# A change to a kernel

A Trainium2 kernel in raw Bass. Each change is traced through the code before it is run; then its result is given, and at the end why.

## The inputs

From the reference program:

~~~python
kernel_name = 'mk_perceiver_d4_seqx_r4_c9b012'
~~~

The reference program's inputs, by name, type and shape:

~~~text
x: float32 [32, 32, 256]
ctx_768: float32 [32, 257, 192]
L0_xattn_Wq: float32 [256, 256]
L0_xattn_bq: float32 [256]
L0_xattn_Wk: float32 [192, 256]
L0_xattn_bk: float32 [256]
L0_xattn_Wv: float32 [192, 256]
L0_xattn_bv: float32 [256]
L0_xattn_Wo: float32 [256, 256]
L0_xattn_bo: float32 [256]
L0_attn_Wq: float32 [256, 256]
L0_attn_Wk: float32 [256, 256]
L0_attn_Wv: float32 [256, 256]
L0_attn_Wo: float32 [256, 256]
L0_attn_Wqp: float32 [256, 256]
L0_attn_Wkp: float32 [256, 256]
L0_attn_lambda_raw: float32 [16]
L0_ffn_gate_w: float32 [256, 8]
L0_ffn_gate_b: float32 [8]
L0_ffn_w1: float32 [8, 256, 1024]
L0_ffn_b1: float32 [8, 1024]
L0_ffn_w2: float32 [8, 1024, 256]
L0_ffn_b2: float32 [8, 256]
L1_xattn_Wq: float32 [256, 256]
L1_xattn_bq: float32 [256]
L1_xattn_Wk: float32 [192, 256]
L1_xattn_bk: float32 [256]
L1_xattn_Wv: float32 [192, 256]
L1_xattn_bv: float32 [256]
L1_xattn_Wo: float32 [256, 256]
L1_xattn_bo: float32 [256]
L1_attn_w_qkv: float32 [256, 768]
L1_attn_w_out: float32 [256, 256]
L1_attn_b_out: float32 [256]
L1_attn_gamma: float32 [256]
L1_attn_beta: float32 [256]
L1_ffn_gate: float32 [256, 16]
L1_ffn_W1: float32 [16, 256, 512]
L1_ffn_b1: float32 [16, 512]
L1_ffn_W2: float32 [16, 512, 256]
L1_ffn_b2: float32 [16, 256]
L2_xattn_Wq: float32 [256, 512]
L2_xattn_Wk: float32 [192, 512]
L2_xattn_Wv: float32 [192, 512]
L2_xattn_Wo: float32 [512, 256]
L2_xattn_bo: float32 [256]
L2_attn_attention_mask: int32 [4, 512]
L2_attn_ln_attn_g: float32 [256]
L2_attn_ln_attn_b: float32 [256]
L2_attn_Wq: float32 [256, 256]
L2_attn_bq: float32 [256]
L2_attn_Wk: float32 [256, 256]
L2_attn_bk: float32 [256]
L2_attn_Wv: float32 [256, 256]
L2_attn_bv: float32 [256]
L2_attn_ln_conv_g: float32 [256]
L2_attn_ln_conv_b: float32 [256]
L2_attn_conv_w: float32 [256, 64, 4]
L2_attn_conv_b: float32 [256]
L2_attn_ln_boom_g: float32 [256]
L2_attn_ln_boom_b: float32 [256]
L2_attn_Wb: float32 [1024, 256]
L2_attn_bb: float32 [1024]
L2_attn_Wu: float32 [256, 1024]
L2_attn_bu: float32 [256]
L2_ffn_Wr: float32 [256, 8]
L2_ffn_br: float32 [8]
L2_ffn_W1: float32 [8, 256, 256]
L2_ffn_b1: float32 [8, 256]
L2_ffn_W2: float32 [8, 256, 256]
L2_ffn_b2: float32 [8, 256]
L3_xattn_Wq: float32 [256, 256]
L3_xattn_bq: float32 [256]
L3_xattn_Wk: float32 [192, 256]
L3_xattn_bk: float32 [256]
L3_xattn_Wv: float32 [192, 256]
L3_xattn_bv: float32 [256]
L3_attn_Wq: float32 [256, 16, 16]
L3_attn_Wk: float32 [256, 16, 16]
L3_attn_Wv: float32 [256, 16, 16]
L3_attn_Wout: float32 [16, 16, 256]
L3_ffn_qw: float32 [256, 256]
L3_ffn_qb: float32 [256]
L3_ffn_kw: float32 [256, 64]
L3_ffn_kb: float32 [64]
L3_ffn_vw: float32 [256, 64]
L3_ffn_vb: float32 [64]
L3_ffn_ow: float32 [256, 256]
L3_ffn_ob: float32 [256]
L3_ffn_gate_w: float32 [256, 8]
L3_ffn_w1: float32 [8, 256, 512]
L3_ffn_w2: float32 [8, 512, 256]
L3_ffn_norm1_w: float32 [256]
L3_ffn_norm2_w: float32 [256]
~~~

## The kernel

This version passes the check below. Parts that the changes do not touch are left out, as marked.

~~~python
from collections import namedtuple
from contextlib import ExitStack, contextmanager, nullcontext
import numpy as np
import concourse.bass as bass
from concourse import mybir
F32, F32R = mybir.dt.float32, mybir.dt.float32r
ALU = mybir.AluOpType
ACT = mybir.ActivationFunctionType
AX = mybir.AxisListType
ds = bass.ds
P = 128
B, S, D = 32, 32, 256
# ... lines 13 to 16 left out
LK, DK = 257, 192
LP = LK + LK % 2
BANK = 512
# ... lines 20 to 26 left out
def constants():
# ... lines 28 to 30 left out
    out["ident"] = np.eye(P, dtype=f)
# ... lines 32 to 46 left out
    out["spare"] = (np.arange(most_blocks(16, 3))[None, :] * P + p[:, None] + 1 - first_result()).astype(f)
# ... lines 48 to 55 left out
def chunks(w):
    k = -(-w.shape[0] // P) * P
    w = np.concatenate([w, np.zeros((k - w.shape[0],) + w.shape[1:], w.dtype)]) if k != w.shape[0] else w
# ... lines 59 to 73 left out
def wo_rows(w, ng, hd):
    w = w.reshape(ng, 4, hd, -1).transpose(0, 2, 1, 3).reshape(ng * hd, 4, -1)
    return np.concatenate([w, np.zeros((P - ng * hd,) + w.shape[1:], w.dtype)]) if ng * hd < P else w
def conv_blocks(w):
    g = w.shape[1]
    out = np.zeros((P, DC, w.shape[2], P), w.dtype)
# ... lines 80 to 84 left out
def packs(i):
# ... lines 86 to 127 left out
    def moe(gate, bias, b1, b2, tiled=True):
# ... lines 129 to 131 left out
        if b1 is not None:
            f.append(("b1", b1.reshape(b1.shape[0], -1, P).transpose(2, 0, 1)))
            b2 = np.tile(b2, (NT if tiled else 1, 1))
            f.append(("b2", np.concatenate([b2, np.zeros((P - b2.shape[0], D), b2.dtype)])))
# ... lines 136 to 147 left out
    pass
@contextmanager
def stage(k, names):
    k.stages += 1
    sems = {n: k.nc.alloc_semaphore(name=f"{n}_{k.stages}") for n in names.split()}
    clear_retired(k)
    with k.nc.Block() as block:
        yield block, namedtuple("Semaphores", sems)(**sems)
    k.retired = list(sems.values())
def clear_retired(k):
    if k.retired:
        k.nc.clear_and_free_semaphores(k.retired)
    k.retired = []
@contextmanager
def buffers(k, dtype=F32, **shapes):
    with ExitStack() as ctx:
        k.buffers += 1
        made = {n: ctx.enter_context(k.nc.sbuf_tensor(f"{n}_{k.buffers}", list(s), dtype)) for n, s in shapes.items()}
        yield namedtuple("Buffers", made)(**made)
def fetch_weights(k, sp):
    i = k.fetched
    if i < min(k.fetch_to, len(k.order)):
        k.fetched += 1
        name = k.order[i]
        width = held(k.fields[name])
        sp.dma_start(k.store[:, i % 2, 0:width], k.packed[name][:, 0:width]).then_inc(k.weights_loaded[i % 2], 16)
FIELDS = "wq wk wv wo bq bk bv bo wqp wkp lam gamma gamma2 beta conv cb g1 b1 g2 b2 g3 b3 gate gb"
FAR = ("ctx_turned", "ctx_rows", "ctx_tails")
Weights = namedtuple("Weights", "at " + FIELDS, defaults=[None] * len(FIELDS.split()))
def held(fields):
    return sum(int(np.prod(shape[1:])) for field, shape in fields if field not in FAR)
def weights(k, name):
    i = k.order.index(name)
    views, at = {}, 0
    for field, shape in k.fields[name]:
        if field in FAR:
            continue
        n = int(np.prod(shape[1:]))
        v = k.store[:, i % 2, at:at + n]
        if len(shape) == 3:
            v = v.rearrange("p (a b) -> p a b", a=shape[1])
        if len(shape) == 4:
            v = v.rearrange("p (a b c) -> p a b c", a=shape[1], b=shape[2])
        views[field] = v
        at += n
    return Weights(at=(k.weights_loaded[i % 2], 16 * (i // 2 + 1)), **views)
def place(k, name, wanted):
    at = 0
    for field, shape in k.fields[name]:
        n = int(np.prod(shape[1:]))
# ... lines 198 to 203 stand in the diff
def load_inputs(k):
    nc = k.nc
    with stage(k, "x_loaded0 x_loaded1 x_loaded2 x_loaded3 consts_loaded noted") as (block, s):
        x_loaded = [s.x_loaded0, s.x_loaded1, s.x_loaded2, s.x_loaded3]
        @block.sync
        def _(sp):
            for pair in range(NT // 2):
                sp.dma_start(k.x[:, 2 * pair:2 * pair + 2, :], k.in_x[:, 2 * pair:2 * pair + 2, :]).then_inc(x_loaded[pair], 16)
            sp.dma_start(k.consts[:], k.in_const).then_inc(s.consts_loaded, 16)
            fetch_weights(k, sp)
            sp.wait_ge(s.consts_loaded, 16)
        @block.scalar
        def _(act):
            act.wait_ge(s.consts_loaded, 16)
            nc.scalar.activation(k.warm[:], k.eps[:, 0:1], ACT.Sqrt)
        @block.vector
        def _(dve):
            for t in range(NT):
                dve.wait_ge(x_loaded[t // 2], 16)
                nc.vector.bn_stats(k.stats[:, t, :], k.x[:, t, :]).then_inc(s.noted, 1)
            for t in range(NT):
                dve.wait_ge(s.noted, t + 1)
                nc.vector.bn_aggr(k.mv[:, t, :], k.stats[:, t, :])
def load_early(k, sp, s, early, ahead=()):
    for dst, src, done in ahead:
        sp.dma_start(dst, src).then_inc(done, 16)
    for dst, src in early:
        sp.dma_start(dst, src).then_inc(s.early_loaded, 16)
    fetch_weights(k, sp)
    if early:
        sp.wait_ge(s.early_loaded, 16 * len(early))
def prepare(k, src, z, ht=None, padded=None, jobs=(), token_major=(), gain=None, shift=None, w_at=None,
            early=(), clear_early=None, fold=None, ahead=(), known=False, once=False, logits=None):
    nc = k.nc
    HT = NT // 2
    HI, LO = 0, 1
    TERMS = ((HI, HI), (HI, LO), (LO, HI))
    ws = [w for _, w, _, _ in jobs] + [w for _, w, _ in token_major]
    starts = [sum(w.shape[2] for w in ws[:n]) for n in range(len(ws) + 1)]
    units = [("channel", n, dst, bias, scale, m) for n, (dst, w, bias, scale) in enumerate(jobs)
             for m in range(w.shape[2] // P)]
    units += [("token", len(jobs) + n, dst, r_, None, q) for n, (dst, w, r_) in enumerate(token_major) for q in range(2)]
    owner = ["act" if n % 2 == 0 and (u[3] is None or (u[0] == "channel" and u[4] == 1.0)) else "dve"
             for n, u in enumerate(units)]
    total = {e: owner.count(e) for e in ("act", "dve")}
    rank = [owner[:n].count(owner[n]) for n in range(len(units))]
    BANKS = 4
    names = ("stats_done aggr_done std_done rstd_done norm_done turned x_gained x_hi x_lo w_hi w_split product_done first_std first_rstd ht_c0 ht_c1 logits_done logits_taken "
             "taken_act taken_dve early_loaded early_cleared folded")
    with stage(k, names) as (block, s), ExitStack() as ctx:
# ... lines 254 to 256 left out
        if logits is not None:
            l = ctx.enter_context(buffers(k, logits=[logits.shape[2], T]))
        if ws and gain is not None:
            f = ctx.enter_context(buffers(k, x=[P, DC, T]))
        def turned_tiles(half, c):
            bank = k.ps[:, 2 * half + c, :]
            if padded is None:
                return ht[:, c, half * 512:(half + 1) * 512], bank
            return padded[:, c, half * 16:(half + 1) * 16, :], bank.rearrange("p (b s) -> p b s", s=S)
        def taken(n, half):
            return (s.taken_act if owner[n] == "act" else s.taken_dve, half * total[owner[n]] + rank[n] + 1)
        def view(unit, half):
            kind, _, dst, _, _, at = units[unit]
            bank = k.ps[:, 4 + (half * len(units) + unit) % BANKS, :]
            if kind == "channel":
                return dst[:, at, half * 512:(half + 1) * 512], bank
            tile = half * HT + 2 * at
            return dst[:, tile:tile + 2, :, 0:16], bank.rearrange("p (t h d) -> p t h d", t=2, d=16)
# ... lines 275 to 278 left out
        def _(pe):
            def turn(half):
                for t in range(HT):
                    pe.wait_ge(s.norm_done, half * HT + t + 1)
                    for c in range(DC):
                        mm = nc.tensor.transpose(k.ps[:, 2 * half + c, t * P:(t + 1) * P],
                                                 z[:, half * HT + t, c * P:(c + 1) * P], k.ident)
                mm.then_inc(s.turned, 1)
            def product(half, n):
# ... lines 288 to 295 left out
                bank = k.ps[:, 4 + turn_ % BANKS, :]
                if kind == "channel":
                    col = starts[wi] + at * P
                    for i, (p1, p2) in enumerate(TERMS):
                        for c in range(DC):
                            mm = nc.tensor.matmul(bank, r.w[:, p1, c, col:col + P],
                                                  r.x[:, p2, c, half * 512:(half + 1) * 512],
                                                  start=i == 0 and c == 0, stop=i == 2 and c == DC - 1)
                else:
                    for t in range(2):
                        tok = (half * HT + 2 * at + t) * P
                        for i, (p1, p2) in enumerate(TERMS):
                            for c in range(DC):
                                mm = nc.tensor.matmul(bank[:, t * D:(t + 1) * D], r.x[:, p1, c, tok:tok + P],
# ... lines 310 to 312 left out
            if fold:
                first, second, bias = fold[0:3]
                n = second.shape[2]
# ... lines 316 to 337 left out
            if logits is not None:
                E = logits.shape[2]
# ... lines 340 to 347 left out
                for t in range(NT):
                    pe.wait_ge(s.logits_taken, t // HT + 1)
                    nc.tensor.transpose(k.ps[:, 6, t * E:(t + 1) * E], l.logits[:, t * P:(t + 1) * P], k.ident[0:E, 0:E])
        @block.scalar
        def _(act):
# ... lines 353 to 409 left out
            if fold:
                product, offset, scale = fold[3:6]
                n = product.shape[2]
# ... lines 413 to 427 left out
            if logits is not None:
                for half in range(2):
                    tokens = slice(half * 512, (half + 1) * 512)
                    act.wait_ge(s.logits_done, half + 1)
                    nc.scalar.copy(l.logits[:, tokens], k.ps[0:logits.shape[2], 4 + half, :]).then_inc(s.logits_taken, 1)
# ... lines 433 to 525 left out
def transpose_channels(k, src, dst, adds):
    nc = k.nc
    with stage(k, "turned added noted") as (block, s):
        @block.tensor
        def _(pe):
            for t in range(NT):
                for c in range(DC):
                    last = nc.tensor.transpose(k.ps[:, t // 2, (t % 2) * D + c * P:(t % 2) * D + (c + 1) * P],
                                               src[:, c, t * P:(t + 1) * P], k.ident)
# ... lines 535 to 555 left out
def cross_attention(k, w, qt, given, clamp=None):
    nc = k.nc
    KB, VB, OB, SB, TB = 0, 2, 3, 4, 0
# ... lines 559 to 563 left out
    with stage(k, names) as (block, s), \
# ... lines 565 to 568 left out
            buffers(k, F32R, w=[P, 2, 2, 2 * D], c=[P, 3, 2, LP], clo=[P, 3, LP]) as r:
# ... lines 570 to 595 left out
        def _(pe):
            def keys_values(m, par, ahead=True, masked=None, between=None):
# ... lines 598 to 602 left out
                for c in range(DC):
                    for t, (wp, cp) in enumerate(factors(m, slice(c * P, (c + 1) * P), slice(0, LP))):
                        last = nc.tensor.matmul(k.ps[:, KB + c, 0:LP], wp, cp, start=t == 0, stop=t == 4)
# ... lines 606 to 616 left out
            def scores(n, par):
                pe.wait_ge(s.keys_ready, n + 1)
                pe.wait_ge(s.spread_ready, n + 1)
                for r4 in range(4):
                    rows = slice(r4 * S, (r4 + 1) * S)
                    for c in range(DC):
                        last = nc.tensor.matmul(k.ps[c * 64:(c + 1) * 64, SB + r4, 0:LK], b.qx[rows, par, c, :, :],
                                                b.key[rows, par, c, :], start=True, stop=True, skip_group_check=True)
                last.then_inc(s.scores_done, 1)
            def turn_tails(group, gpar, last=False):
                pe.wait_ge(s.tails_ready, group * BT + BT)
                pe.wait_ge(s.values_ready, group * BT + BT + 2 if not last else B)
                nc.tensor.transpose(k.ps[:, VB, 0:P], b.tails[:, gpar, :], k.ident).then_inc(s.tails_turned, 1)
            def turn_probs(n, par, final):
                if not final:
                    pe.wait_ge(s.keys_ready, n + 2)
                for pair in range(2):
                    pe.wait_ge(s.probs_ready, 2 * n + pair + 1)
                    for half in range(2):
                        for r4 in range(2 * pair, 2 * pair + 2):
                            at = (2 * half + r4 % 2) * P
                            last = nc.tensor.transpose(k.ps[:, TB + pair, at:at + P], b.p[:, par, r4, half * P:(half + 1) * P],
                                                       k.ident)
# ... lines 640 to 643 left out
                    pe.wait_ge(s.turned_dve, group * BT + BT)
                    pe.wait_ge(s.tail_masked, group + 1)
                    pe.wait_ge(s.values_placed, group + 1)
                    if not first:
                        pe.wait_ge(s.y_added, group)
                for b_ in range(BT):
                    out = by_pair(k.ps[b_ * S:(b_ + 1) * S, OB, 0:16 * 17].rearrange("p (h d) -> p h d", d=17), c, e)
                    nc.tensor.matmul(out, b.own_tails[:, b_, c, e, :], by_pair(b.tail_values[:, gpar], c, e), start=True,
                                     stop=False, skip_group_check=True)
                for r4 in range(4):
                    h = c * 8 + 2 * r4 + e
                    for half in range(2):
                        for b_ in range(BT):
                            last = nc.tensor.matmul(k.ps[b_ * S:(b_ + 1) * S, OB, h * 17:(h + 1) * 17],
                                                    b.pt[:, gpar * BT + b_, half, r4, c, e, :],
                                                    b.val[:, gpar * BT + b_, half, h, :], start=False, stop=half == 1,
                                                    skip_group_check=True)
                if c == 1 and e == 1:
                    last.then_inc(s.pv_done, 1)
            def turn_outputs(group):
                pe.wait_ge(s.o_ready, group + 1)
                for c in range(DC):
                    last = nc.tensor.transpose(k.ps[:, OB, c * P:(c + 1) * P],
                                               b.o[:, c * 8:(c + 1) * 8, :].rearrange("p h d -> p (h d)"), k.ident)
                last.then_inc(s.ot_done, 1)
            def output_product(group):
                pe.wait_ge(s.ot_ready, group + 1)
                for c in range(DC):
                    last = nc.tensor.matmul(k.ps[:, OB, D:2 * D], b.ot[:, c, :], w.wo[:, c, :], start=c == 0, stop=c == DC - 1)
                last.then_inc(s.y_done, 1)
            def body(it, first, last):
                for gpar in range(2):
                    group = 2 * it + gpar
                    begin, end = first and gpar == 0, last and gpar == 1
                    for j in range(BT):
                        n = group * BT + j
                        final = end and j == BT - 1
                        parts = {} if begin else {1: (0, 1), 2: (2, 3)}
                        own = [(group - 1, 1 - gpar, part // 2, part % 2, first and gpar == 1) for part in parts.get(j, ())]
                        if not final:
                            keys_values(n + 1, (j + 1) % 2, not (begin and j == 0), group if j == 1 and not begin else None,
                                        own[0] if own else None)
                        if j == 3 and not begin:
                            turn_outputs(group - 1)
                        turn_probs(n, j % 2, final)
                        if j == 0 and not begin:
                            turn_tails(group - 1, 1 - gpar)
                        if not final:
                            scores(n + 1, (j + 1) % 2)
                        if own:
# ... lines 694 to 707 stand in the diff
            body(0, True, False)
            for it in range(1, NT // 2 - 1):
                body(it, False, False)
            body(NT // 2 - 1, False, True)
            turn_tails(NT - 1, 1, last=True)
            for part in range(4):
                probs_values(NT - 1, 1, part // 2, part % 2, False)
            turn_outputs(NT - 1)
            output_product(NT - 1)
        @block.scalar
        def _(act):
            def take_keys(n, par):
                act.wait_ge(s.keys_done, n + 1)
                for c in range(DC):
                    last = nc.scalar.activation(b.key[:, par, c, :], k.ps[:, KB + c, 0:LK], ACT.Identity, bias=w.bk[:, c:c + 1])
                last.then_inc(s.keys_ready, 1)
            def exponentials(n, par, first):
                if not first:
                    act.wait_ge(s.tails_ready, n - 1)
                for r4 in range(4):
                    if r4 % 2 == 0:
                        act.wait_ge(s.max_ready, 2 * n + 1 + r4 // 2)
                    score = b.sc[:, r4, :] if clamp else k.ps[:, SB + r4, 0:LK]
                    last = nc.scalar.activation(b.p[:, par, r4, :], score, ACT.Exp, bias=b.nmax[:, par, r4:r4 + 1])
                    if r4 % 2:
                        last.then_inc(s.probs_ready, 1)
                    if r4 == 1 and n + 1 < B:
                        take_keys(n + 1, 1 - par)
            def take_turned_outputs(group):
                act.wait_ge(s.ot_done, group + 1)
                nc.scalar.copy(b.ot[:].rearrange("p c q -> p (c q)"), k.ps[:, OB, 0:D]).then_inc(s.ot_ready, 1)
            def body(it, first, last):
                for gpar in range(2):
                    group = 2 * it + gpar
                    begin, end = first and gpar == 0, last and gpar == 1
                    for j in range(BT):
                        n = group * BT + j
                        final = end and j == BT - 1
                        if j == 3 and not begin:
                            take_turned_outputs(group - 1)
                        act.wait_ge(s.turned_done, 2 * n + 1)
                        nc.scalar.copy(b.pt[:, gpar * BT + j, :, 0:2].rearrange("p a r c e q -> p a (r c e q)"),
                                       k.ps[:, TB, :].rearrange("p (a n) -> p a n", a=2)).then_inc(s.turned_act, 1)
                        if not final:
                            exponentials(n + 1, (j + 1) % 2, begin and j == 0)
            act.wait_ge(*w.at)
            for u, part in ((0, w.wk), (1, w.wv)):
                nc.scalar.copy(r.w[:, 0, :, u * D:(u + 1) * D], part).then_inc(s.w_hi, 1)
            take_keys(0, 0)
            exponentials(0, 0, True)
# ... lines 758 to 824 left out
        def _(dve):
# ... lines 826 to 835 left out
            def maxima(n, par):
                dve.wait_ge(s.scores_done, n + 1)
                for half in range(2):
                    rs = slice(2 * half, 2 * half + 2)
                    score = k.ps[:, SB + rs.start:SB + rs.stop, 0:LK]
# ... lines 841 to 918 left out
def absorbed_attention(k, w, qt, given, rows):
# ... lines 920 to 922 left out
    SB, TB, CB, UB, QB, XB = 0, 2, 3, 4, 5, 7
# ... lines 924 to 927 left out
    with stage(k, names) as (block, s), \
# ... lines 929 to 931 left out
            buffers(k, F32R, q=[P, 2, 2, 2, BT, NH, S], c=[P, 2, 2, LP], clo=[P, 2, LP]) as r:
# ... lines 933 to 944 left out
        def _(pe):
# ... lines 946 to 957 left out
            def scores(n, par, gpar, j):
                pe.wait_ge(s.ctx_low, n + 1)
                pe.wait_ge(s.ctx_split, n + 1)
                for g in range(NG):
# ... lines 962 to 964 left out
                    for t, (qp, cp) in enumerate(factors):
                        last = nc.tensor.matmul(k.ps[:, SB + g, 0:LP], qp, cp, start=t == 0, stop=t == 4)
                last.then_inc(s.scores_done, 1)
            def turn_probs(n, par):
                pe.wait_ge(s.probs_ready, n + 1)
                for half in range(2):
                    for g in range(NG):
                        last = nc.tensor.transpose(k.ps[:, TB, half * 256 + g * P:half * 256 + (g + 1) * P],
                                                   b.p[:, par, g, half * P:(half + 1) * P], k.ident)
# ... lines 974 to 982 left out
                        last = nc.tensor.matmul(k.ps[:, UB, g * 256:g * 256 + DK], b.pt[:, par, half, g * P:(g + 1) * P],
                                                given.rows[:, par, half, :], start=half == 0, stop=half == 1)
                last.then_inc(s.u_done, 1)
            def turn_weighted(n, par, first):
                pe.wait_ge(s.u_added, n + 1)
                if not first:
                    pe.wait_ge(s.ut_ready, n)
                for c in range(2):
                    for g in range(NG):
                        last = nc.tensor.transpose(k.ps[:, CB, c * 256 + g * P:c * 256 + (g + 1) * P],
                                                   b.u[:, par, g, c * P:(c + 1) * P], k.ident)
                last.then_inc(s.u_turned, 1)
            def head_outputs(group, gpar, first):
                pe.wait_ge(s.ut_ready, (group + 1) * BT)
                if not first:
                    pe.wait_ge(s.v_ready, group)
                for pair in range(4):
                    for c in range(2):
                        for e in range(2):
                            h = 2 * pair + e
                            last = nc.tensor.matmul(k.ps[e * HD:(e + 1) * HD, XB, pair * P:(pair + 1) * P],
                                                    w.wv[:, c, h * HD:(h + 1) * HD], b.ut[:, gpar, c, :, h, :],
                                                    start=c == 0, stop=c == 1, skip_group_check=True)
                last.then_inc(s.v_done, 1)
            def output_product(group):
                pe.wait_ge(s.v_ready, group + 1)
                for c in range(4):
                    last = nc.tensor.matmul(k.ps[:, QB, 0:D], b.vo[:, c, :], w.wo[:, c, :], start=c == 0, stop=c == 3)
                last.then_inc(s.y_done, 1)
            def body(it, first, last):
                for gpar in range(2):
                    group = 2 * it + gpar
                    begin, end = first and gpar == 0, last and gpar == 1
                    for j in range(BT):
                        n = group * BT + j
                        final = end and j == BT - 1
                        turn_probs(n, j % 2)
                        if not final:
                            if j == BT - 1:
                                pe.wait_ge(s.q_ready, 2 * group + 4)
                            scores(n + 1, (j + 1) % 2, gpar if j < BT - 1 else 1 - gpar, (j + 1) % BT)
                        if not (begin and j == 0):
                            turn_weighted(n - 1, (j + 1) % 2, begin and j == 1)
                        weighted_context(n, j % 2, None if begin and j < 2 else 4 * it + 2 * gpar + j // 2, begin and j == 0)
                        if j < 2 and not end:
                            if j == 0 and not (first and gpar <= 1):
                                pe.wait_ge(s.y_added, group - 1)
                            absorbed_queries(group + 1, 1 - gpar, j)
                        if not begin:
                            if j == 2:
                                head_outputs(group - 1, 1 - gpar, first and gpar == 1)
# ... lines 1034 to 1043 stand in the diff
            body(NT // 2 - 1, False, True)
            turn_weighted(B - 1, 1, False)
            head_outputs(NT - 1, 1, False)
            output_product(NT - 1)
        @block.scalar
        def _(act):
            def exponentials(n, par):
                act.wait_ge(s.max_ready, n + 1)
                for g in range(NG):
                    last = nc.scalar.activation(b.p[:, par, g, :], k.ps[:, SB + g, 0:LK], ACT.Exp,
                                                bias=b.nmax[:, par, g:g + 1], accum_out=b.sums[:, par, g:g + 1])
                last.then_inc(s.probs_ready, 1)
            def take_turned_probs(n, par):
                act.wait_ge(s.turned, n + 1)
                nc.scalar.copy(b.pt[:, par].rearrange("p h q -> p (h q)"), k.ps[:, TB, :]).then_inc(s.pt_ready, 1)
            def take_weighted(n, par):
                act.wait_ge(s.u_done, n + 1)
                act.wait_ge(s.rsum_ready, n + 1)
                for g in range(NG):
                    last = nc.scalar.activation(b.u[:, par, g, 0:DK], k.ps[:, UB, g * 256:g * 256 + DK], ACT.Copy,
                                                scale=b.rsum[:, par, g:g + 1])
                last.then_inc(s.u_ready, 1)
            def take_turned(n, gpar, j):
                act.wait_ge(s.u_turned, n + 1)
                nc.scalar.copy(b.ut[:, gpar, :, j, :, :].rearrange("p c h q -> p c (h q)"),
                               k.ps[:, CB, :].rearrange("p (c q) -> p c q", c=2)).then_inc(s.ut_ready, 1)
            def take_queries(group, gpar, chunk):
                act.wait_ge(s.q_done, 2 * group + chunk + 1)
                for e in range(2):
                    last = nc.scalar.copy(r.q[:, gpar, HI, chunk, :, e:NH:2, :].rearrange("p b c q -> p c b q"),
                                          k.ps[:, QB + e, :].rearrange("p (c b q) -> p c b q", c=4, b=BT))
                last.then_inc(s.q_hi, 1)
            def body(it, first, last):
                for gpar in range(2):
                    group = 2 * it + gpar
                    begin, end = first and gpar == 0, last and gpar == 1
                    for j in range(BT):
                        n = group * BT + j
                        final = end and j == BT - 1
                        take_turned_probs(n, j % 2)
                        if not (begin and j == 0):
                            take_turned(n - 1, gpar if j else 1 - gpar, (j - 1) % BT)
                        if not final:
                            exponentials(n + 1, (j + 1) % 2)
                        take_weighted(n, j % 2)
                        if j < 2 and not end:
                            take_queries(group + 1, 1 - gpar, j)
            take_queries(0, 0, 0)
            take_queries(0, 0, 1)
            exponentials(0, 0)
            body(0, True, False)
# ... lines 1095 to 1128 left out
        def _(dve):
# ... lines 1130 to 1137 left out
            def maxima(n, par):
                dve.wait_ge(s.scores_done, n + 1)
                nc.vector.tensor_reduce(b.nmax[:, par, :], k.ps[:, SB:SB + NG, 0:LK], AX.X, ALU.max,
# ... lines 1141 to 1163 left out
            def take_outputs(group):
                dve.wait_ge(s.v_done, group + 1)
                nc.vector.tensor_copy(b.vo[:].rearrange("p c q -> p (c q)"), k.ps[:, XB, :]).then_inc(s.v_ready, 1)
# ... lines 1167 to 1220 left out
def self_attention(k, w, qt, kt, v, into, causal=False, relu=False, scale=0.25, more=(), after=None):
    nc = k.nc
    sets = [(qt, kt), *more]
    SB, TB, PB, OB, YB = 0, 4, 5, 6, 7
# ... lines 1225 to 1228 left out
    with stage(k, names) as (block, s), \
# ... lines 1230 to 1235 left out
        def score_banks():
            return k.ps[:, SB:SB + 4, 0:P].rearrange("p r (b l) -> p r b l", b=BT)
        @block.tensor
        def _(pe):
            def scores(i):
                for done in spread_by:
                    pe.wait_ge(done, i + 1)
                if causal:
                    for r in range(4):
                        rows = slice(r * S, (r + 1) * S)
                        for c in range(DC):
                            nc.tensor.matmul(k.ps[c * 64:(c + 1) * 64, SB + r, 0:P], k.same[rows, :],
                                             spread(k.causal[rows, :], BT, 1), start=True, stop=False, skip_group_check=True)
                for b_ in range(BT):
                    for m, (_, keys) in enumerate(sets):
                        for r in range(4):
                            rows = slice(r * S, (r + 1) * S)
                            for c in range(DC):
                                own = i * P + b_ * S
                                last = nc.tensor.matmul(k.ps[c * 64:(c + 1) * 64, SB + r, b_ * S:(b_ + 1) * S],
# ... lines 1256 to 1259 left out
            def turn_probs(i):
                pe.wait_ge(s.probs_ready, i + 1)
                for r in range(4):
                    last = nc.tensor.transpose(k.ps[:, TB, r * P:(r + 1) * P], b.p[:, r, :, :].rearrange("p b l -> p (b l)"),
                                               k.ident)
# ... lines 1265 to 1273 left out
            def turn_outputs(i):
                pe.wait_ge(s.o_ready, i + 1)
                for c in range(DC):
                    last = nc.tensor.transpose(k.ps[:, OB, c * P:(c + 1) * P],
                                               b.o[:, c * 8:(c + 1) * 8, :].rearrange("p h d -> p (h d)"), k.ident)
# ... lines 1279 to 1300 left out
            if after == "turned":
                for half in range(2):
                    for t in range(4):
                        pe.wait_ge(s.z_ready, half * 4 + t + 1)
                        for c in range(DC):
                            last = nc.tensor.transpose(k.ps[:, 2 * half + c, t * P:(t + 1) * P],
                                                       into[:, half * 4 + t, c * P:(c + 1) * P], k.ident)
# ... lines 1308 to 1455 left out
def phase_features(k, w, qk, ph, amp, sn, cs):
# ... lines 1457 to 1460 left out
    with stage(k, names) as (block, s), \
# ... lines 1462 to 1542 left out
        def _(pe):
# ... lines 1544 to 1552 left out
            for u in range(2):
                pe.wait_ge(s.spread_done, u + 1)
                for c in range(DC):
                    for half in range(2):
                        for t in range(4):
                            mm = nc.tensor.transpose(k.ps[:, 4 * u + 2 * c + half, t * P:(t + 1) * P],
                                                     roots(u)[:, (half * 4 + t) * DC + c, :], k.ident)
                        mm.then_inc(s.wide_done, 1)
def gate(k, w, n_exp, top, kind, comb, comb_t):
# ... lines 1562 to 1567 left out
    with stage(k, mm_name) as (block, s), \
# ... lines 1569 to 1571 left out
        def _(pe):
# ... lines 1573 to 1583 left out
            if comb_t is not None:
                pe.wait_ge(s.comb_ready, 1)
                for t in range(NT):
                    mm = nc.tensor.transpose(k.ps[0:E, 2 + t // 4, (t % 4) * P:(t % 4 + 1) * P], comb[:, t, :], k.ident)
# ... lines 1588 to 1864 left out
def mixture(k, w, n_exp, hid, top, kind, w1, w2, func, b1, into, finish=None):
# ... lines 1866 to 1872 left out
    XB, HB, YB, IB = 0, 2, 6, 2
# ... lines 1874 to 1876 left out
    with stage(k, names) as (block, s), \
# ... lines 1878 to 1888 left out
        w1_loaded, w2_loaded = [s.w1_loaded0, s.w1_loaded1], [s.w2_loaded0, s.w2_loaded1]
        b1_loaded, sent = [s.b1_loaded0, s.b1_loaded1], [s.sent0, s.sent1]
        x_loaded = [s.x_loaded0, s.x_loaded1, s.x_loaded2, s.x_loaded3]
        returned = [s.back0, s.back1, s.back2, s.back3, s.back4, s.back5, s.back6, s.back7]
        def hidden_bank(par, h):
            return k.ps[:, HB + (h % 4 if HC >= 4 else 2 * par + h), 0:P]
        def result_rows(t):
            return k.results[k.dump:k.dump + top * T, :].rearrange("(n t p) d -> p n t d", t=NT, p=P)[:, :, t, :]
        @block.sync
        def _(sp):
            def load_w1(n, par):
                e = sp.value_load(u.expert[0:1, ds(n, 1)], min_val=0, max_val=n_exp - 1)
                sp.dma_start(b.w1[:, par], w1[ds(e, 1)].rearrange("a p c n -> (a p) c n")).then_inc(w1_loaded[par], 16)
                if b1 is not None:
                    sp.dma_start(b.b1[:, par, :], b1[:, ds(e * HC, HC)]).then_inc(b1_loaded[par], 16)
                return e
            def load_w2(e, par):
                sp.dma_start(b.w2[:, par], w2[ds(e, 1)].rearrange("a p h d -> (a p) h d")).then_inc(w2_loaded[par], 16)
            def body(n, par):
                sp.wait_ge(s.g_ready, (n + 1) * HC)
                e = load_w1(n + 2, par)
                sp.wait_ge(s.y_done, n + 1)
                load_w2(e, par)
            sp.dma_start(k.rows.rearrange("(t p) d -> p t d", p=P), k.z[:]).then_inc(s.z_kept, 16)
            sp.wait_ge(s.experts_ready, 1)
            for par in range(2):
                e = load_w1(par, par)
                if par == 0:
                    sp.wait_ge(x_loaded[0], 16)
                load_w2(e, par)
            fetch_weights(k, sp)
            with sp.Fori(0, (NB - 2) // 2) as it:
                for par in range(2):
                    body(2 * it + par, par)
            for n in range((NB - 2) // 2 * 2, NB - 2):
                body(n, n % 2)
            sp.wait_ge(sent[0], 16 * ((NB + 1) // 2))
            sp.wait_ge(sent[1], 16 * (NB // 2))
            for t in range(0, NT, 2):
                sp.dma_start(b.back[:, t], result_rows(t)).then_inc(returned[t], 16)
            if finish is not None:
                for t in range(NT):
                    sp.wait_ge(s.finished, t + 1)
                    sp.dma_start(k.out[:, t], k.x[:, t]).then_inc(k.stored, 16)
                sp.wait_ge(k.stored, 16 * NT)
        @block.tensor
        def _(pe):
            if kind == "capacity":
                pe.wait_ge(*w.at)
                for t in range(NT):
                    for c in range(DC):
# ... lines 1940 to 1945 stand in the diff
            nc.tensor.matmul(k.ps[:, 7, 0:W], r_.ones[:], flat, start=True, stop=True)
            nc.tensor.matmul(k.ps[:, 1, 0:W], r_.before[:], flat, start=True, stop=False)
            for t in range(NT - 1):
# ... lines 1949 to 1954 stand in the diff
                    mm = nc.tensor.matmul(k.ps[:, IB, 0:NC], r_.hot[:, n, t, :], r_.ids[:, n, t, :], start=n == 0 and t == 0,
                                          stop=n == top - 1 and t == NT - 1)
            mm.then_inc(s.rows_done, 1)
            def turn(n, slot, turns):
                pe.wait_ge(x_loaded[slot], 16 * (turns + 1))
                for c in range(DC):
                    mm = nc.tensor.transpose(k.ps[:, XB + slot % 2, c * P:(c + 1) * P], b.x[:, slot, c * P:(c + 1) * P], k.ident)
                mm.then_inc(s.xt_done, 1)
            def hidden(n, par, turns, first):
                pe.wait_ge(w1_loaded[par], 16 * (turns + 1))
                pe.wait_ge(s.xt_ready, n + 1)
                for h in range(HC):
                    if not first or par * HC + h >= 4:
                        pe.wait_ge(s.g_ready, n * HC + h - 3)
                    for c in range(DC):
                        mm = nc.tensor.matmul(hidden_bank(par, h), b.w1[:, par, c, h * P:(h + 1) * P], b.xt[:, par, c, :],
                                              start=c == 0, stop=c == DC - 1)
                    mm.then_inc(s.h_done, 1)
            def outputs(n, par, turns, first):
                pe.wait_ge(w2_loaded[par], 16 * (turns + 1))
                if not first:
                    pe.wait_ge(s.y_ready, n - 1)
                for h in range(HC):
                    pe.wait_ge(s.g_ready, n * HC + h + 1)
                    mm = nc.tensor.matmul(k.ps[:, YB + par, 0:D], b.g[:, par, h, :], b.w2[:, par, h, :],
                                          start=h == 0, stop=h == HC - 1)
                mm.then_inc(s.y_done, 1)
            def body(n, slot, rounds, first=False, last=False):
                par, turns = slot % 2, 2 * rounds + slot // 2
                hidden(n, par, turns, first)
                if not last:
                    turn(n + 1, (slot + 1) % 4, rounds + (slot + 1) // 4)
                outputs(n, par, turns, first)
            def biases():
                for t in range(NT):
# ... lines 1990 to 1995 stand in the diff
                nc.tensor.transpose(k.ps[0:W, YB + 1, 0:P], f.comb[:].rearrange("p t e -> p (t e)"), k.ident).then_inc(s.comb_turned, 1)
            turn(0, 0, 0)
            if b1 is not None:
                pe.wait_ge(s.comb_spread, 1)
            for slot in range(4):
                body(slot, slot, 0, first=slot < 2)
            with pe.Fori(1, (NB - 1) // 4) as it:
                for slot in range(4):
                    body(4 * it + slot, slot, it)
            for n in range((NB - 1) // 4 * 4, NB):
                body(n, n % 4, n // 4, last=n == NB - 1)
            if b1 is not None:
                biases()
        @block.scalar
        def _(act):
            def body(n, par, turns):
                if b1 is not None:
                    act.wait_ge(b1_loaded[par], 16 * (turns + 1))
                for h in range(HC):
                    act.wait_ge(s.h_done, n * HC + h + 1)
                    if b1 is not None:
                        nc.scalar.activation(b.g[:, par, h, :], hidden_bank(par, h), func,
                                             bias=b.b1[:, par, h:h + 1]).then_inc(s.g_ready, 1)
                    else:
                        nc.scalar.activation(b.g[:, par, h, :], hidden_bank(par, h), func).then_inc(s.g_ready, 1)
            nc.scalar.copy(r_.ones[:], k.ones)
            nc.scalar.copy(r_.before[:], k.before).then_inc(s.rounded, 1)
            act.wait_ge(s.step, 1 if kind == "capacity" else 3)
            nc.scalar.activation(f.pr[:], f.l[:] if kind == "capacity" else f.pr[:], ACT.Exp,
                                 scale=-1.0 if kind == "capacity" else 1.0).then_inc(s.exp_done, 1)
            nc.scalar.activation(f.warm[:], k.ones[:, 0:1], func)
            with act.Fori(0, NB // 2) as it:
                for par in range(2):
                    body(2 * it + par, par, it)
            if NB % 2:
                body(NB - 1, 0, NB // 2)
            nc.scalar.activation(k.warm[:], k.eps[:, 0:1], ACT.Sqrt)
            act.wait_ge(sent[0], 16 * ((NB + 1) // 2))
            act.wait_ge(sent[1], 16 * (NB // 2))
            for t in range(1, NT, 2):
                act.dma_start(b.back[:, t], result_rows(t)).then_inc(returned[t], 16)
            if finish is not None:
                for t in range(NT):
                    act.wait_ge(s.summed, (t // 2 * 2) * top + 2 * top - 1 + t % 2)
                    if t:
                        act.wait_ge(s.squared, t)
                    nc.scalar.activation(fin.square[:], into[:, t, :], ACT.Square, scale=1.0 / 16,
                                         accum_out=fin.mean[:, t:t + 1]).then_inc(s.squared, 1)
                    if t % 4 == 3:
                        act.wait_ge(s.squared, t + 1)
# ... lines 2046 to 2066 left out
        def _(dve):
# ... lines 2068 to 2138 left out
            step(nc.vector.scalar_tensor_tensor(f.pads[:], k.ps[:, IB, 0:NB], 0.0, k.spare[:, 0:NB], ALU.is_equal, ALU.mult))
# ... lines 2140 to 2164 left out
            def take_turned(n, par):
                dve.wait_ge(s.xt_done, n + 1)
                nc.vector.tensor_copy(b.xt[:, par], k.ps[:, XB + par, 0:D].rearrange("p (c t) -> p c t", c=DC)).then_inc(s.xt_ready, 1)
# ... lines 2168 to 2187 left out
            for pair in range(0, NT, 2):
                if b1 is not None:
                    dve.wait_ge(s.bias_done, pair + 2)
                for n in range(top):
                    for t in (pair, pair + 1):
# ... lines 2193 to 2197 left out
                        if n == 0 and b1 is not None:
                            sofar = k.ps[:, HB + t // 2, t % 2 * D:(t % 2 + 1) * D]
# ... lines 2200 to 2224 left out
def convolve(k, w, hp, ct, twice, once):
    nc = k.nc
    taps = w.conv.shape[2]
# ... lines 2228 to 2249 left out
def pool_keys(k, q, key, v, into):
    nc = k.nc
    PAIRS = NT // 2
    with stage(k, "queries_averaged keys_ready keys_averaged values_ready added noted") as (block, s), \
# ... lines 2254 to 2270 left out
        def _(dve):
            def weigh(out, bank, a, pair):
                return nc.vector.tensor_tensor(out[:, 2 * pair:2 * pair + 2, :].rearrange("p t (h d) -> p t h d", d=16),
                                               k.ps[:, bank, :].rearrange("p (t h d) -> p t h d", t=2, d=16),
# ... lines 2275 to 2299 left out
def wide_cross_attention(k, w, ht, given, turned, rows):
    nc = k.nc
    SB, PB, UB, XB, OB, QB = 0, 1, 2, 3, 4, 5
# ... lines 2303 to 2305 left out
    with stage(k, names) as (block, s), \
# ... lines 2307 to 2323 left out
        def _(pe):
# ... lines 2325 to 2332 left out
            def scores(i):
# ... lines 2334 to 2339 left out
                for c, (q, ctx) in enumerate(((b.q0, given.c0), (b.q1, given.c1))):
                    for j in range(BT):
                        mm = nc.tensor.matmul(k.ps[j * S:(j + 1) * S, SB, 0:LK], q[:, i % 2, j * S:(j + 1) * S],
                                              ctx[:, slot, j, :], start=c == 0, stop=c == 1, skip_group_check=True)
                mm.then_inc(s.scores_done, 1)
            def turn_probs(i):
                pe.wait_ge(s.tail_spread, i + 1)
                for half in range(2):
                    nc.tensor.transpose(k.ps[:, PB, half * P:(half + 1) * P], b.p[:, half * P:(half + 1) * P], k.ident)
                nc.tensor.transpose(k.ps[:, PB, 2 * P:3 * P], b.pb[:], k.ident).then_inc(s.turned, 1)
# ... lines 2350 to 2360 left out
            def turn_weighted(i):
                pe.wait_ge(s.u_ready, i + 1)
                for c in range(2):
                    mm = nc.tensor.transpose(k.ps[:, XB, c * P:(c + 1) * P], b.u[:, c * P:(c + 1) * P], k.ident)
# ... lines 2365 to 2385 left out
        def _(act):
# ... lines 2387 to 2391 left out
            def exponentials(i):
                act.wait_ge(s.max_ready, i + 1)
                nc.scalar.activation(b.p[:], k.ps[:, SB, 0:LK], ACT.Exp, bias=b.nmax[:, 0:1],
# ... lines 2395 to 2412 left out
        def _(dve):
            def maxima(i):
                dve.wait_ge(s.scores_done, i + 1)
                nc.vector.tensor_reduce(b.nmax[:], k.ps[:, SB, 0:LK], AX.X, ALU.max, negate=True).then_inc(s.max_ready, 1)
# ... lines 2417 to 2423 left out
            def take_turned_weighted(i):
                dve.wait_ge(s.u_turned, i + 1)
                nc.vector.tensor_copy(b.ut[:].rearrange("p r c -> p (r c)"), k.ps[:, XB, 0:2 * P]).then_inc(s.ut_ready, 1)
# ... lines 2427 to 2453 left out
def build(nc, args, packed, fields, order):
# ... lines 2455 to 2461 left out
    with ExitStack() as ctx:
        def sb(name, *shape):
            return ctx.enter_context(nc.sbuf_tensor(f"{name}_sb", list(shape), F32))
# ... lines 2465 to 2468 left out
        k.consts = sb("consts", P, int(k.in_const.shape[1]))
# ... lines 2470 to 2472 left out
        for name, a in made.items():
            made[name] = k.consts[:, at:at + a.shape[1]]
            at += a.shape[1]
        k.ident, k.head8, k.seq4, k.causal, k.first = (
            made[n] for n in ("ident", "head8", "seq4", "causal", "first"))
        k.before, k.ones, k.down8, k.down16, k.mean = (made[n] for n in ("before", "ones", "down8", "down16", "mean"))
# ... lines 2479 to 2482 left out
        k.steps, k.firsts, k.spare = (made[n] for n in ("steps", "firsts", "spare"))
# ... lines 2484 to 2486 left out
        k.ps = ctx.enter_context(nc.psum_tensor("ps", [P, 8, BANK], F32))
# ... lines 2488 to 2496 left out
        for name in order:
# ... lines 2498 to 2500 left out
            if name == "L2_xattn":
                rows = place(k, "L3_xattn", "ctx_rows").rearrange("p (n h d) -> p n h d", n=B, h=2)
                tails = place(k, "L3_xattn", "ctx_tails")
                with buffers(k, qt=[P, 4, T], c=[P, 2, 2, LP], rows=[P, 2, 2, DK], tails=[P, BT, NT, DK]) as b:
# ... lines 2505 to 2509 left out
            if name in ("L0_xattn", "L1_xattn"):
                with buffers(k, qt=[P, DC, T], c=[P, 3, 2, LP], t0=[P, B], t1=[DK - P, B], vt=[P, NT, 16, 17]) as b:
# ... lines 2512 to 2567 left out
            if name == "L2_attn":
                pad = w.conv.shape[2] - 1
# ... lines 2570 to 2588 left out
def kernel(**inputs):
# ... lines 2590 to 2594 left out
    ctx = np.zeros((B, DK, LP), np.float32)
# ... lines 2596 to 2601 left out
    for name, parts in packs(i).items():
        if name in order:
            fields[name] = [(f, a.shape) for f, a in parts]
# ... lines 2605 to 2611 left out
    args = {n: nc.dram_tensor(f"in_{n}", a.shape, mybir.dt.from_np(a.dtype), kind="ExternalInput").ap()
# ... lines 2613 to 2617 left out
~~~

## The check

Each version is built for the chip and then run in the instruction-level simulator with its race detector on. The run must end, and the outputs must be finite and agree with the reference within bounds. A version can fail by a data race, a semaphore race, a deadlock, NaN or inf, wrong values, a read of memory that it has not written, or a refusal by the build. The simulator fills memory that was never written with NaN and refuses most reads of bytes that still belong to an earlier tile. The race detector takes semaphore waits and drains, with what follows from them, as order. Queue order serves between TensorE's matmuls and transposes, except in the row-tile case below; on another engine it does not order a compute instruction's write after an earlier compute instruction's read, whatever the distance. It also counts as data races, when nothing orders them, two engines on one PSUM bank and 32-partition quadrant, reads included; two matmuls from different row tiles of one tiling mode into one bank and quadrant; and two Pool instructions in which different Q7 cores both read or both write the same 16 partitions, the cores being counted from each operand's start partition. A wait on an engine's compute instruction covers its earlier compute instructions. Most reads of SBUF or PSUM bytes last written under another tensor's name are refused, padding included.

## Change 1, to the kernel above

~~~diff
--- before.py
+++ after.py
@@ -198,6 +198,9 @@
         if field == wanted:
             return k.packed[name][:, at:at + n]
         at += n
+def keep_awake(k, bank, n):
+    for _ in range(n):
+        k.nc.tensor.matmul(bank, k.ident, k.consts[:, 0:bank.shape[1]], start=True, stop=True)
 def spread(ap, n, axis):
     shape = list(ap.shape)
     return ap.unsqueeze(axis).broadcast_to(shape[:axis] + [n] + shape[axis:])
@@ -694,14 +697,18 @@
                             probs_values(*own[1])
                         if j == 3 and not begin:
                             output_product(group - 1)
+            spare = k.ps[:, SB + 3, LP:BANK]
+            keep_awake(k, spare, 2)
             pe.wait_ge(*w.at)
             pe.wait_ge(s.t_ordered, 2)
             for c, t in ((0, b.t0), (1, b.t1)):
                 kr = P if c == 0 else DK - P
                 last = nc.tensor.matmul(k.ps[0:B, 7, 0:D], t[:], w.wv[0:kr, c, :], start=c == 0, stop=c == 1)
             last.then_inc(s.tail_done, 1)
+            keep_awake(k, spare, 2)
             pe.wait_ge(s.w_split, 2)
             keys_values(0, 0, ahead=False)
+            keep_awake(k, spare, 2)
             pe.wait_ge(s.tail_ready, 1)
             scores(0, 0)
             pe.wait_ge(s.values_ready, 1)
@@ -1034,10 +1041,14 @@
                             if j == 3:
                                 output_product(group - 1)
             pe.wait_ge(*w.at)
+            spare = k.ps[:, XB, 0:D]
             for chunk in range(2):
+                keep_awake(k, spare, 4)
                 absorbed_queries(0, 0, chunk)
+            keep_awake(k, spare, 4)
             pe.wait_ge(s.q_ready, 2)
             scores(0, 0, 0, 0)
+            keep_awake(k, spare, 3)
             body(0, True, False)
             with pe.Fori(1, NT // 2 - 1) as it:
                 body(it, False, False)
@@ -1940,6 +1951,8 @@
                         mm = nc.tensor.matmul(k.ps[:, 6, t * E:(t + 1) * E], k.ht[:, c, t * P:(t + 1) * P], w.gate[:, c, :],
                                               start=c == 0, stop=c == DC - 1)
                 mm.then_inc(s.logits_done, 1)
+            spare = k.ps[:, HB + 3, 0:D]
+            keep_awake(k, spare, 4)
             pe.wait_ge(s.rounded, 1)
             pe.wait_ge(s.mask_ready, 1)
             flat = r_.mask[:].rearrange("p t e -> p (t e)")
@@ -1949,6 +1962,7 @@
                 mm = nc.tensor.matmul(k.ps[:, 1, (t + 1) * E:W], r_.ones[:], spread(r_.mask[:, t, :], NT - 1 - t, 1),
                                       start=False, stop=t == NT - 2)
             mm.then_inc(s.ranks_done, 1)
+            keep_awake(k, spare, 6)
             for n in range(top):
                 pe.wait_ge(s.hot_ready, n + 1)
                 for t in range(NT):
@@ -1990,6 +2004,7 @@
                     bank = k.ps[:, HB + t // 2, t % 2 * D:(t % 2 + 1) * D]
                     nc.tensor.matmul(bank, k.ident, into[:, t, :], start=True, stop=False)
                     nc.tensor.matmul(bank, turned.comb_t[0:W, t, :], w.b2[0:W, :], start=False, stop=True).then_inc(s.bias_done, 1)
+            keep_awake(k, spare, 8)
             pe.wait_ge(s.idx_ready, 1)
             if b1 is not None:
                 pe.wait_ge(s.comb_ready, 1)
~~~

### Trace

1. Hunks in order:
 - `keep_awake(k, bank, n)`: new helper issuing n fp32 matmuls of `k.ident` by `k.consts[:, 0:width]` into a given bank, with no wait and no increment.
 - `cross_attention`: `spare = k.ps[:, SB + 3, LP:BANK]`, two matmuls before `w.at`, two after `tail_done`, two after `keys_values(0, 0, ...)`.
 - `absorbed_attention`: `spare = k.ps[:, XB, 0:D]`, groups of 4, 4, 4 and 3 around `absorbed_queries` and `scores(0, 0, 0, 0)`.
 - `mixture`, first part: `spare = k.ps[:, HB + 3, 0:D]`, 4 matmuls before the wait on `rounded`.
 - `mixture`, second: 6 after `ranks_done`.
 - `mixture`, third: 8 before the wait on `idx_ready`.

2. Helper operands. `k.ident` is 128 columns of `k.consts`, both F32 in SBUF. The output is F32 PSUM on 128 partitions. The widths are 254 (512 - 258) in `cross_attention` and 256 in the others, so each output stays inside one 2 KiB bank. `k.consts` holds `ident`, `spare` and much more; the 128 columns of `ident` alone do not reach 256. `before` and `ones` are also passed as matmul constants, and `before` is rounded whole as a stationary operand. The exact sum depends on lines left out; nothing printed points to a shortage. The bytes are written by `sp.dma_start(k.consts[:], k.in_const)`, and in that stage sync waits for `consts_loaded` at 16 before the block ends. The attention and mixture stages come later. Both operands start at partition 0 and the array tile is the full one, so no row-tile question arises for the helper alone. Legal and written.

3. `absorbed_attention`, bank 7. Constants: SB 0, TB 2, CB 3, UB 4, QB 5, XB 7. `take_queries` reads `QB + e` for e = 0, 1, which is banks 5 and 6. `scores` writes banks from 0 upward, read by `exponentials`. Bank 7 is written by `head_outputs` and read by `take_outputs` after `v_done`. Does any spare matmul follow the first `v_done`? The last call is `keep_awake(k, spare, 3)` before `body(0, True, False)`. Inside that body the first `head_outputs` is at gpar 1, j 2. All 19 spare matmuls therefore precede it on the TensorE queue, and the wait on `v_done` at 1 covers them. The start=True of `head_outputs` overwrites what they left. Nothing printed reads bank 7 earlier. The `absorbed_queries` body is left out, but its reader uses 5 and 6. Closed by `dve.wait_ge(s.v_done, group + 1)`.

4. `mixture`, bank HB + 3 = 5. Setup banks printed: 6 for logits, 7 and 1 for totals and ranks, IB = 2 for rows, YB + 1 = 7 for the `comb` transpose. Does a setup reader touch bank 5? `f.pads` reads bank 2; the other DVE setup lines are partly left out, but no printed matmul puts setup results in bank 5. The ranks group in bank 1 is finished at `stop=t == NT - 2` before the 6 are issued, and they address another bank anyway. The zero region of a start=True matmul is its own bank only, so a group in another bank is untouched.

5. `mixture`, first real use of bank 5. `hidden_bank(par, h)` is HB + h % 4 for HC >= 4, or HB + 2 * par + h. Bank 5 is h = 3, or par 1 with h 1. Its matmul starts with `start=c == 0` and is queued after the 8. ScalarE reads it only after `act.wait_ge(s.h_done, n * HC + h + 1)`, which covers the earlier TensorE instructions. `biases()` runs at the end, when no spare matmul is left. The third call sits at the indent of `pe`'s body, after the `def biases()` body, so it is not repeated per bias. Closed.

6. `cross_attention`, bank numbers. KB 0, VB 2, OB 3, SB 4, TB 0. SB + 3 = 7. The tail product is `k.ps[0:B, 7, 0:D]`, with B = 32: bank 7, partitions 0 to 31, columns 0 to 255. The spare is bank 7, all 128 partitions, columns 258 to 511. The columns are disjoint, but bank and quadrant 0 are shared.

7. First two matmuls. They come before the product on the same TensorE queue, and the stage has only begun. The reader of the product must wait for `tail_done`, which covers them. Closed by `last.then_inc(s.tail_done, 1)`. The first product matmul has start=True, so the bits set earlier do no harm.

8. Middle two matmuls. Order on TensorE:
 - product, then `last.then_inc(s.tail_done, 1)`
 - `keep_awake(k, spare, 2)` on bank 7
 - `pe.wait_ge(s.w_split, 2)`
 - `keys_values(0, 0, ahead=False)`
 - `keep_awake(k, spare, 2)` on bank 7
 - `pe.wait_ge(s.tail_ready, 1)`
 - `scores(0, 0)`, which writes bank 7 at r4 = 3.

 In the passing code `tail_ready` is what stands between the product and the next writer of bank 7. Some engine evacuates `k.ps[0:B, 7, 0:D]` after `tail_done` reaches 1 and then raises `tail_ready`. TensorE cannot read PSUM and GPSIMD has no access, so the reader is ScalarE or VectorE. Its lines are left out.

9. Is that read ordered with the middle pair? From the reader to the pair there is no wait: TensorE goes straight from the increment to the pair. From the pair to the reader, `tail_done` is raised by an instruction in front of the pair, so it does not cover it. Could the reader wait on something later, such as `keys_done`? That would cover the middle pair, but the last pair is issued after `keys_values(0, 0, ...)`, with nothing between it and the first wait on `tail_ready`. To be ordered with both, the read would have to follow a TensorE increment placed after the last pair; none exists before `tail_ready`, and waiting on anything later, such as `scores_done`, would deadlock. The remaining escape is a reader ordered after the middle pair through `keys_done` and before the last through some wait inside `keys_values`; for a reader of `tail_done` the middle pair already conflicts.

10. Do disjoint columns excuse it? The Trainium skill's PSUM page says that two different engines on one bank and 32-partition quadrant collide even at disjoint columns, and asks for guarding by bank and quadrant. The check counts the same thing as a data race. The middle pair writes bank 7 in quadrants 0 to 3 while the reader takes quadrant 0.

11. Values. The start=True of the spare clears bits in bank 7 but not data, and the product is finished by then, so its numbers survive; in `scores` each matmul is start=True. No semaphore gains an increment, so there is no deadlock or semaphore race.

12. Weighing: the absorbed and mixture additions close. The cross-attention pairs after `tail_done` share bank 7, quadrant 0, with the evacuation of the tail product, and no wait orders them. This holds on every schedule, since the detector goes by order and not by timing. The forecast is a data race by PSUM bank conflict in the first cross-attention stage.

Verdict before the run: it fails with a data race (chance of passing: 5 in 100).

### Result

The version failed with a data race.

~~~text
PsumBankConflict: PSUM bank conflict (core 0): DVE READ(ps) and the earlier PE WRITE(ps) both use PSUM bank 7, partitions 0-31, and nothing orders them: the earlier instruction is PE instruction #68 and engine DVE is only synchronized with PE instructions through #44.
Prior Instruction I-375 :  PE Matmult out=[dt.float32@ps_set+3842:[[4096, 128], [1, 254]]] in=[dt.float32@consts_sb_set:[[1032, 128], [1, 254]], dt.float32@consts_sb_set:[[1032, 128], [1, 128]]] start_tensor_calc=True stop_tensor_calc=True tile_size=(128, 128) tile_position=(0, 0) 
Current Instruction I-3851 : DVE TensorTensor wait:S[ones_set_3]>=2 out=[dt.float32@vtail_4_set:[[272, 32], [17, 16], [1, 16]]] in=[dt.float32@ps_set+3584:[[4096, 32], [1, 256]], dt.float32@store_sb_set+2052:[[8704, 32], [1, 256]]] op=AluOpType.add  update:S[tail_ready_3]++1
~~~

## Trying a fix

Steps 9 and 10 found it. The reader is the DVE TensorTensor raising `tail_ready`, ordered through PE #44; PE #68 is a 254-column spare matmul in bank 7. The spare needs a bank without a setup reader: `OB`, bank 3, first read after `pv_done`.

~~~diff
--- before.py
+++ after.py
@@ -698,5 +698,5 @@
                         if j == 3 and not begin:
                             output_product(group - 1)
-            spare = k.ps[:, SB + 3, LP:BANK]
+            spare = k.ps[:, OB, 0:D]
             keep_awake(k, spare, 2)
             pe.wait_ge(*w.at)
~~~

All six spare matmuls leave bank 7, so only the tail product precedes the DVE read there. In bank 3 they precede the first `probs_values` on the TensorE queue, with full row tiles on both sides, and a reader behind `pv_done` is covered. The 256 columns fit `k.consts`, 1032 wide by the message. What remains is a left-out use of bank 3 during setup, or a hidden fault in the later stages; both look unlikely. Chance of passing: 88 in 100.

The patched version passed the check.

The run confirms that moving the spare to bank 3 clears the conflict and the check found no second fault behind it; it was not run on a chip. The patch cures the fault: all six matmuls stay and no wait is added. "first read after `pv_done`" and "full row tiles on both sides" rest partly on left-out lines, which the pass supports. The absorbed and mixture hunks passed with the rest, not alone.

## Why change 1 failed

The rule is in the message and the check, and the PSUM page agrees: two engines on one bank and 32-partition quadrant need an order, even at disjoint columns. Before the change, the next printed writer of bank 7 was `scores(0, 0)`, behind the `tail_ready` wait. On a chip the accesses would do harm whenever they overlap: that page reports `PSUM_COLLISION` and mostly wrong reads for this pairing (not run here).

The trace in hindsight. Steps 8 to 10 decided it, and their conclusion holds.

Step 3 is false in "All 19 spare matmuls". Two chunks of 4, then 4, then 3 make 15. Its conclusion stands.

Step 2 left the width of `k.consts` to unseen lines; the message prints a row of 1032, so 256 columns fit. Step 8 left the reader open between ScalarE and VectorE; the message names DVE. Step 9 is too strict in "the read would have to follow a TensorE increment placed after the last pair": as its next sentence allows, a read behind `keys_done`, with a TensorE wait on that read in front of the last pair, would be ordered with both pairs. The code has no such order: the message has DVE ordered after PE instructions only through #44, and nothing orders the read with PE #68. The patched version leaves the order of the stream as it was and changes only the bank and the columns that the spares write.

To carry over. When filler matmuls are added to a TensorE stream, list every bank whose evacuation may still be running between the producer's increment and the next wait on its reader, and keep the filler out of those banks and quadrants, even at unused columns, or place it where a wait orders it with the reader.
